# A change to a kernel

A Trainium2 kernel in raw Bass. Each change is traced through the code before it is run; then its result is given, and at the end why.

## The inputs

The reference program's inputs, by name, type and shape:

~~~text
L0_attn_hidden_states: float32 [1, 2048, 512]
L0_attn_q_w: float32 [512, 512]
L0_attn_q_b: float32 [512]
L0_attn_k_w: float32 [512, 512]
L0_attn_k_b: float32 [512]
L0_attn_v_w: float32 [512, 512]
L0_attn_v_b: float32 [512]
L0_attn_o_w: float32 [512, 512]
L0_attn_o_b: float32 [512]
L0_ffn_sw1: float32 [256, 512]
L0_ffn_swg: float32 [256, 512]
L0_ffn_sw2: float32 [512, 256]
L0_ffn_rw1: float32 [16, 256, 128]
L0_ffn_rwg: float32 [16, 256, 128]
L0_ffn_rw2: float32 [16, 128, 256]
L0_ffn_Wg: float32 [16, 512]
L0_ffn_Wdown: float32 [128, 512]
L0_ffn_Wup: float32 [512, 128]
L0_ffn_biases: float32 [16]
L1_attn_w_qkv: float32 [512, 1536]
L1_attn_w_out: float32 [512, 512]
L1_attn_q_gamma: float32 [32]
L1_attn_k_gamma: float32 [32]
L1_ffn_w_router: float32 [512]
L1_ffn_wq: float32 [512, 2048]
L1_ffn_bq: float32 [2048]
L1_ffn_wk: float32 [512, 1024]
L1_ffn_bk: float32 [1024]
L1_ffn_wv: float32 [512, 1024]
L1_ffn_bv: float32 [1024]
L1_ffn_wo: float32 [2048, 512]
L1_ffn_w_gate: float32 [512, 2048]
L1_ffn_w_up: float32 [512, 2048]
L1_ffn_w_down: float32 [2048, 512]
L1_ffn_ln1_w: float32 [512]
L1_ffn_ln2_w: float32 [512]
~~~

## The kernel

This version passes the check below. Parts that the changes do not touch are left out, as marked.

~~~python
from contextlib import ExitStack
import numpy as np
import concourse.bass as bass
from concourse import mybir
P = 128
F32 = mybir.dt.float32
F32R = mybir.dt.float32r
BF16 = mybir.dt.bfloat16
U32 = mybir.dt.uint32
I32 = mybir.dt.int32
ALU = mybir.AluOpType
ACT = mybir.ActivationFunctionType
AX = mybir.AxisListType.X
T = 2048
D = 512
NT = T // P
NC = D // P
TB = 512
NB = T // TB
BT = TB // P
BANK = 512
# ... lines 22 to 24 left out
H0, HD = 16, 32
# ... lines 26 to 29 left out
NS = SEL // P
NHQ, NHK, HDF = 16, 8, 128
INTER = 2048
def raw(ap):
    return ap.bitcast(F32)
class Chain:
    def __init__(self, eng, sem):
        self.eng, self.sem, self.n = eng, sem, 0
# ... lines 38 to 42 left out
    last = None
# ... lines 44 to 47 left out
        last = pe.matmul(out, al, bh, start=False, stop=stop and end, **kw)
    return last
def mm32(pe, out, parts, start=True, stop=True, **kw):
    last = None
    for n, (a, b) in enumerate(parts):
        last = pe.matmul(out, a, b, start=start and n == 0, stop=stop and n == len(parts) - 1, **kw)
# ... lines 54 to 57 left out
    def sb(self, name, shape, dt=F32):
        return self.stack.enter_context(self.nc.sbuf_tensor(self.tag + name, shape, dt))
# ... lines 60 to 98 left out
class SplitWeights:
    def __init__(self, G, M, tag, jobs, cols=1024, ring=2, stage=None, first=0, held=0):
        self.ring, self.first, self.held = ring, first, held
        self.w_in = [G.sem(f"{tag}w_in{n}") for n in range(ring)]
        self.w_hi, self.w_lo = G.sem(tag + "w_hi"), G.sem(tag + "w_lo")
        self.pieces, self.upto = [], []
        for hi, lo, src in jobs:
            chunks, n = src.shape[1], src.shape[2]
            step = max(1, min(chunks, cols // n))
            for c in range(0, chunks, step):
                part = slice(c * n, (c + step) * n)
                self.pieces.append((hi[:, part], lo[:, part], src[:, c:c + step, :]))
            self.upto.append(len(self.pieces))
        self.stage = stage or M.sb(tag + "stage", [P, ring, max(p[0].shape[1] for p in self.pieces)])
    def at(self, n):
        return self.stage[:, (n + self.first) % self.ring, 0:self.pieces[n][0].shape[1]]
    def load(self, queue, first=0, end=None):
        for n in range(first, len(self.pieces) if end is None else end):
            src = self.pieces[n][2]
            if n >= self.ring:
                queue.wait_ge(self.w_lo, n - self.ring + 1)
            queue.dma_start(self.at(n).rearrange("p (c n) -> p c n", c=src.shape[1]), src
                            ).then_inc(self.w_in[n % self.ring], 16)
    def high(self, act, first=0, end=None):
        for n in range(first, len(self.pieces) if end is None else end):
            hi = self.pieces[n][0]
            if n >= self.held:
                act.wait_ge(self.w_in[n % self.ring], 16 * ((n - self.held) // self.ring + 1))
            act.activation(hi, self.at(n), ACT.Copy).then_inc(self.w_hi, 1)
    def low(self, dve, first=0, end=None):
        for n in range(first, len(self.pieces) if end is None else end):
            hi, lo = self.pieces[n][:2]
            dve.wait_ge(self.w_hi, n + 1)
            dve.tensor_tensor(lo, self.at(n), raw(hi), ALU.subtract).then_inc(self.w_lo, 1)
    def ready(self, pe, job):
        pe.wait_ge(self.w_lo, self.upto[job])
def stage_keys(nc, G, I, S, weights):
# ... lines 136 to 144 left out
    G.wt_out = G.sem("kv_wtout")
# ... lines 146 to 151 left out
    with ExitStack() as stack:
        M = Memory(nc, stack, "kv_")
# ... lines 154 to 201 left out
        def _(pe):
# ... lines 203 to 235 left out
            for t in range(NT):
# ... lines 237 to 251 left out
                if t == GATES:
                    pe.wait_ge(p1, NB)
                    for n in range(NT):
                        cols = slice((n % BT) * P, (n % BT + 1) * P)
# ... lines 256 to 268 left out
        def _(act):
# ... lines 270 to 279 left out
            def high(t):
                act.wait_ge(xt_ready, t + 1)
                act.activation(xTh[:, :, t * P:(t + 1) * P], turned(t), ACT.Copy).then_inc(hi_ready, 1)
# ... lines 283 to 293 left out
            weights.high(act, 0, 2)
            high(0)
            high(1)
# ... lines 297 to 299 left out
            weights.high(act, 2, 4)
            for t in range(NT):
                if t in (1, 3):
                    root(2 + t // 2)
                if t < AHEAD:
                    high(2 * t + 2)
                    high(2 * t + 3)
                if t + 1 < AHEAD:
                    normal(2 * t + 4)
                if t in (0, 2):
                    weights.high(act, 4 + t // 2, 5 + t // 2)
# ... lines 311 to 320 left out
                if TURNED < t:
                    b = t - TURNED - 1
                    if b < NB:
                        act.wait_ge(wt_mm, b + 1)
                        act.activation(wT(b), pss[SMALL][0:EXPERTS, :], ACT.Copy).then_inc(wt_sb, 1)
            act.wait_ge(wt_mm, NB)
            act.activation(wT(NB - 1), pss[SMALL][0:EXPERTS, :], ACT.Copy).then_inc(wt_sb, 1)
        @block.vector
        def _(dve):
            chain = Chain(dve, link)
            def statistics(g):
                cols = slice(g * BT, (g + 1) * BT)
# ... lines 333 to 340 left out
            def scales(g):
                cols = slice(g * BT, (g + 1) * BT)
# ... lines 343 to 346 left out
            def low(t):
                dve.wait_ge(hi_ready, t + 1)
                cols = slice(t * P, (t + 1) * P)
                dve.tensor_tensor(xTl[:, :, cols], turned(t), raw(xTh[:, :, cols]), ALU.subtract).then_inc(lo_ready, 1)
# ... lines 351 to 382 left out
            weights.low(dve, 0, 2)
            low(0)
            low(1)
            statistics(1)
            scales(1)
            weights.low(dve, 2, 4)
            dve.wait_ge(bias_in, 48)
            for t in range(NT):
# ... lines 391 to 394 left out
                if t < AHEAD:
                    low(2 * t + 2)
                    low(2 * t + 3)
# ... lines 398 to 405 left out
                if t in (0, 2):
                    weights.low(dve, 4 + t // 2, 5 + t // 2)
# ... lines 408 to 415 left out
        G.sum_of = sum_of
# ... lines 417 to 424 left out
def stage_experts(nc, G, I, S):
    xl_mm, xl_hi, xl_lo = (G.sem("ex_" + n) for n in ("xl_mm", "xl_hi", "xl_lo"))
    w_in, wb_in = ([G.sem(f"ex_{n}{k}") for k in range(2)] for n in ("w_in", "wb_in"))
    w_hi, w_lo, g_mm, u_mm, rw_done = (G.sem("ex_" + n) for n in ("w_hi", "w_lo", "g_mm", "u_mm", "rw"))
# ... lines 429 to 434 left out
    with ExitStack() as stack:
        M = Memory(nc, stack, "ex_")
        xlh, xll = M.sb("xlh", [P, T], F32R), M.sb("xll", [P, T], F32R)
        wdh, wdl = G.wd
        queries = SplitWeights(G, M, "atw_", [(G.wqh[:, :], G.wql[:, :], I["qT"].rearrange("(c p) n -> p c n", p=P))],
# ... lines 440 to 447 left out
        G.acc = acc
# ... lines 449 to 454 left out
        def _(sp):
            def load(e, par, early):
                if not early:
                    sp.wait_ge(w_lo, e - 1)
                sp.dma_start(ws[:, par, :], I["ew"][bass.ds(e, 1), :, :].rearrange("a p n -> (a p) n")
                             ).then_inc(w_in[par], 16)
                if not early:
                    sp.wait_ge(rw_done, (e - 1) * U)
                sp.dma_start(wb[:, par, :], S.wscr[bass.ds(e, 1), :].rearrange("a n -> (a n)").partition_broadcast(P)
                             ).then_inc(wb_in[par], 16)
            load(0, 0, True)
            load(1, 1, True)
            with sp.Fori(1, EXPERTS // 2) as i:
                for par in range(2):
                    load(i * 2 + par, par, False)
            queries.load(sp)
        @block.tensor
        def _(pe):
            for b in range(NB):
                cols = slice(b * TB, (b + 1) * TB)
# ... lines 475 to 481 left out
            def gates(i, k):
                n = i * 2 * U + k
                par, b, half = where(k % (2 * U))
                if k % U == 0:
                    wait(pe, w_lo, i * 2 + k // U + 1)
# ... lines 487 to 518 left out
        def _(act):
            def latent(b):
                act.wait_ge(xl_mm, b + 1)
                act.activation(xlh[:, b * TB:(b + 1) * TB], acc[b][:, :], ACT.Copy).then_inc(xl_hi, 1)
            def split(i, e):
# ... lines 524 to 526 left out
                act.activation(wh[:, e % 2, :], ws[:, e % 2, :], ACT.Copy).then_inc(w_hi, 1)
# ... lines 528 to 532 left out
            def high(i, k):
                n = i * 2 * U + k
                act.wait_ge(h_done, n + 1)
                wait(act, down_done, n - RING + 1)
                act.activation(hh[:, k % RING, :], h[:, k % RING, :], ACT.Copy).then_inc(hh_done, 1)
# ... lines 538 to 543 left out
            def body(i, first, last):
                for k in range(2 * U):
                    high(i, k)
# ... lines 547 to 550 left out
                    if last and k in QUERIES_AT:
                        queries.high(act, QUERIES_AT.index(k), QUERIES_AT.index(k) + 1)
            looped(act, EXPERTS // 2, body)
        @block.gpsimd
        def _(pool):
            def split(i, e):
                n = i * 2 + e
                pool.wait_ge(w_hi, n + 1)
                pool.tensor_tensor(wl[:, e % 2, :], ws[:, e % 2, :], raw(wh[:, e % 2, :]), ALU.subtract).then_inc(w_lo, 1)
            def low(i, k):
                n = i * 2 * U + k
                pool.wait_ge(hh_done, n + 1)
                wait(pool, down_done, n - RING + 1)
                pool.tensor_tensor(hl[:, k % RING, :], h[:, k % RING, :], raw(hh[:, k % RING, :]), ALU.subtract
                                   ).then_inc(hl_done, 1)
            split(0, 0)
            def body(i, first, last):
                for k in range(2 * U):
                    low(i, k)
# ... lines 570 to 573 left out
        def _(dve):
# ... lines 575 to 580 left out
            for b in range(NB):
                cols = slice(b * TB, (b + 1) * TB)
                dve.wait_ge(xl_hi, b + 1)
                dve.tensor_tensor(xll[:, cols], acc[b][:, :], raw(xlh[:, cols]), ALU.subtract).then_inc(xl_lo, 1)
# ... lines 585 to 601 left out
            def body(i, first, last):
                for k in range(2 * U):
# ... lines 604 to 606 left out
                    if last and k in QUERIES_AT:
                        queries.low(dve, QUERIES_AT.index(k), QUERIES_AT.index(k) + 1)
            looped(dve, EXPERTS // 2, body)
def stage_attend0(nc, G, I):
# ... lines 611 to 614 left out
    G.u_mm = G.sem("o0_u_mm")
    acc_hi, acc_lo = G.sem("at_acc_hi"), G.sem("at_acc_lo")
    with ExitStack() as stack:
        M = Memory(nc, stack, "at_")
        qh, ql = G.wqh, G.wql
        weights = SplitWeights(G, M, "o0s_", [
            (h[:, :], l[:, :], I[n + "T"].rearrange("(c p) n -> p c n", p=P))
            for n, (h, l) in (("sw1", G.sw["sw1"]), ("swg", G.sw["swg"]), ("o", (qh, ql)))], cols=D, ring=NC, stage=G.stage)
# ... lines 623 to 641 left out
        def _(sp):
            sp.dma_start(qb[:, :], I["q_b"]).then_inc(b_in, 16)
            weights.load(sp)
        @block.tensor
        def _(pe):
            def queries(b, groups):
                cols = slice(b * TB, (b + 1) * TB)
# ... lines 649 to 664 left out
            def shared_part(half, name):
                wh, wl = G.sw[name]
                cols = [slice(c * HID + half * P, c * HID + half * P + P) for c in range(NC)]
# ... lines 668 to 712 left out
        def _(act):
            for b in range(NB):
                act.activation(G.acch[:, b * TB:(b + 1) * TB], G.acc[b][:, :], ACT.Copy).then_inc(acc_hi, 1)
# ... lines 716 to 718 left out
            def high(n):
                act.wait_ge(qp_done, n + 1)
                wait(act, a_mm, n - NC + 1)
                act.activation(feature(n)[0], G.X[:, n, :], ACT.Copy).then_inc(qh_done, 1)
            def features(b):
                for g in range(NC):
                    n = b * NC + g
                    if b > 0:
                        high(n - NC)
# ... lines 728 to 735 left out
            for b in range(NB):
                if b + 1 < NB:
                    features(b + 1)
                else:
                    for g in range(NC):
                        high(b * NC + g)
                for g in range(NC):
                    n = b * NC + g
                    if b == NB - 1 and 1 <= g <= 2:
                        weights.high(act, cuts[b] + g - 1, cuts[b] + g)
                    act.wait_ge(zs_mm, n + 1)
                    wait(act, at_done, n - 1)
                    act.activation(zs[:, n % 2, :], G.ps[n % 2][:, :], ACT.Copy).then_inc(zs_sb, 1)
                if b < NB - 1:
                    if cuts[b] == shared:
                        act.wait_ge(q_mm, UN)
                    weights.high(act, cuts[b], cuts[b + 1])
        @block.gpsimd
        def _(pool):
# ... lines 755 to 762 left out
            pool.tensor_tensor(kvl[:, :, :], G.kvb[:, :, :], raw(kvh[:, :, :]), ALU.subtract).then_inc(kv_lo, 1)
# ... lines 764 to 776 left out
            for n in range(UN):
                pool.wait_ge(qh_done, n + 1)
                hi, lo = feature(n)
                pool.tensor_tensor(lo, G.X[:, n, :], raw(hi), ALU.subtract).then_inc(ql_done, 1)
        @block.vector
        def _(dve):
            chain = Chain(dve, link)
            for b in range(NB):
                cols = slice(b * TB, (b + 1) * TB)
                dve.wait_ge(acc_hi, b + 1)
                dve.tensor_tensor(G.accl[:, cols], G.acc[b][:, :], raw(G.acch[:, cols]), ALU.subtract).then_inc(acc_lo, 1)
# ... lines 788 to 794 left out
            for b in range(NB):
# ... lines 796 to 805 left out
                dve.scalar_tensor_tensor(zz[:, b % 2, :], raw(zh[:, :]), second[:, :], zi[:, :], ALU.mult, ALU.add
# ... lines 807 to 809 left out
                for g in range(NC):
                    n = b * NC + g
                    if b == NB - 1 and 1 <= g <= 2:
                        weights.low(dve, cuts[b] + g - 1, cuts[b] + g)
# ... lines 814 to 816 left out
                if b < NB - 1:
                    weights.low(dve, cuts[b], cuts[b + 1])
def stage_output0(nc, G, I, S):
    names = ("r", "t", "h", "hh", "hl", "ath", "atl", "o_mm", "x1")
    r_done, t_done, h_done, hh_done, hl_done, ath_done, atl_done, o_mm, x1_done = (G.sem("o0_" + n) for n in names)
# ... lines 822 to 830 left out
    with ExitStack() as stack:
        M = Memory(nc, stack, "o0_")
        w = dict(G.sw, o=(G.wqh, G.wql))
        jobs = []
        for name, src, cols in (("sw2", "sw2T", 2 * D), ("up", "wupT", D)):
            w[name] = (M.sb(name + "h", [P, cols], F32R), M.sb(name + "l", [P, cols], F32R))
            jobs.append((w[name][0][:, :], w[name][1][:, :], I[src].rearrange("(c p) n -> p c n", p=P)))
        jobs.append((G.qw[:, 0, :], G.qw[:, 1, :], I["w_qkv"][:, 0:D].rearrange("(c p) n -> p c n", p=P)))
        weights = SplitWeights(G, M, "o0w_", jobs, cols=D, ring=NC, stage=G.stage)
# ... lines 840 to 853 left out
        def split(b, g):
            cols = slice(b * TB, (b + 1) * TB)
# ... lines 856 to 868 left out
        def _(sp):
            weights.load(sp, 0, NC)
# ... lines 871 to 880 left out
            def key_weights(c):
                n = PIECES + c
                sp.wait_ge(weights.w_lo, n - NC + 1)
                sp.dma_start(G.stage[:, n % NC, :], I["w_qkv"][c * P:(c + 1) * P, D:2 * D]).then_inc(k_in[c], 16)
            load_x(0)
            load_x(1)
            for t in range(NT):
                if t >= 1:
                    store(t - 1)
                if 1 <= t < NT - 1:
                    load_x(t + 1)
                if t == 1:
                    weights.load(sp, NC, None)
# ... lines 894 to 899 stand in the diff
                sp.wait_ge(xn_stored[n], 16 * len(range(n, NT, RING)))
        @block.gpsimd
        def _(pool):
            pool.wait_ge(b_in, 16)
            def biased(t):
# ... lines 905 to 918 left out
        def _(pe):
            def shared(b):
                cols = slice(b * TB, (b + 1) * TB)
# ... lines 922 to 929 left out
            def output(t):
# ... lines 931 to 936 left out
                rows = slice(k * P, (k + 1) * P)
# ... lines 938 to 943 left out
                parts += [((G.acch[:, t * P:(t + 1) * P], G.accl[:, t * P:(t + 1) * P]), cut("up", D, 0, 0, D))]
                mm3(pe, G.ps[4 + t % 2][:, :], parts, start=False).then_inc(o_mm, 1)
# ... lines 946 to 977 left out
        def _(act):
# ... lines 979 to 984 left out
            def highs(n):
                b, half = n // 2, n % 2
                act.wait_ge(h_done, n + 1)
                wait(act, o_mm, (b - 1) * BT)
                act.activation(hsh[:, b % 2, half, :], r[n % 2], ACT.Copy).then_inc(hh_done, 1)
            def attended(b, groups):
                if groups:
                    act.wait_ge(u_mm, 4 * (b + 1))
                for g in groups:
                    act.activation(split(b, g)[0], G.X[:, b * NC + g, :], ACT.Copy).then_inc(ath_done, 1)
# ... lines 995 to 1005 left out
            def key_high(c):
                act.wait_ge(k_in[c], 16)
                if c == 0:
                    act.wait_ge(o_mm, NT)
                act.activation(G.acch[:, c * D:(c + 1) * D], G.stage[:, (PIECES + c) % NC, :], ACT.Copy).then_inc(kh_done, 1)
            def high(t):
                act.wait_ge(xt_ready, t + 1)
                act.activation(G.xTh[:, :, t * P:(t + 1) * P], G.ps[6 + t % 2].rearrange("p (c n) -> p c n", c=NC),
                               ACT.Copy).then_inc(hi_ready, 1)
# ... lines 1015 to 1021 left out
            weights.high(act, 0, QUERIES)
            highs(2)
            for t in range(NT):
                b, k = t // BT, t % BT
                if t >= 2:
                    high(t - 2)
# ... lines 1028 to 1032 left out
                for n in pieces_at(b, k):
                    act.wait_ge(u_mm, 4 * NB)
                    weights.high(act, n, n + 1)
                attended(b + 1, groups_at(b, k))
            high(NT - 2)
            high(NT - 1)
# ... lines 1039 to 1041 left out
        def _(dve):
# ... lines 1043 to 1047 left out
            def lows(n):
                b, half = n // 2, n % 2
                dve.wait_ge(hh_done, n + 1)
                dve.tensor_tensor(hsl[:, b % 2, half, :], r[n % 2], raw(hsh[:, b % 2, half, :]), ALU.subtract
                                  ).then_inc(hl_done, 1)
            def attended(b, groups):
                for g in groups:
                    dve.wait_ge(ath_done, b * NC + g + 1)
                    hi, lo = split(b, g)
                    dve.tensor_tensor(lo, G.X[:, b * NC + g, :], raw(hi), ALU.subtract).then_inc(atl_done, 1)
            def total(t):
                dve.wait_ge(o_mm, t + 1)
# ... lines 1060 to 1068 left out
            def scales(t):
                s = slice(t % 2, t % 2 + 1)
# ... lines 1071 to 1075 left out
            def low(t):
                dve.wait_ge(hi_ready, t + 1)
                cols = slice(t * P, (t + 1) * P)
                dve.tensor_tensor(G.xTl[:, :, cols], G.ps[6 + t % 2].rearrange("p (c n) -> p c n", c=NC),
                                  raw(G.xTh[:, :, cols]), ALU.subtract).then_inc(lo_ready, 1)
            def key_low(c):
                dve.wait_ge(kh_done, c + 1)
                part = slice(c * D, (c + 1) * D)
                dve.tensor_tensor(G.accl[:, part], G.stage[:, (PIECES + c) % NC, :], raw(G.acch[:, part]), ALU.subtract
# ... lines 1085 to 1099 left out
            weights.low(dve, 0, QUERIES)
            lows(2)
            dve.memset(G.score[:, :], 0.0)
            for t in range(NT):
# ... lines 1104 to 1106 left out
                if t >= 2:
                    low(t - 2)
# ... lines 1109 to 1115 left out
                for n in pieces_at(b, k):
                    weights.low(dve, n, n + 1)
                attended(b + 1, groups_at(b, k))
            low(NT - 2)
            low(NT - 1)
            for c in range(NC):
                key_low(c)
            score(NT - 1)
            dve.wait_ge(kl_done, NC)
            dve.wait_ge(sc_done, NT)
def stage_qkv(nc, G, I, S):
# ... lines 1127 to 1145 stand in the diff
        y, t1, t2 = (M.sb(n, [P, 2, D]) for n in ("y", "t1", "t2"))
        yh, yl = M.sb("yh", [P, 2, 2, NC, P], F32R), M.sb("yl", [P, 2, 2, NC, P], F32R)
        vs = M.sb("vs", [P, 2, H0, 2 * HD])
        scores = G.kvb[0:NT, 0, :]
        vbuf = [vs[:, t % 2, :, :] for t in range(NT - 1)] + [t1[:, :, :].rearrange("p k (h d) -> p (k h) d", d=2 * HD)]
# ... lines 1151 to 1153 left out
        def store_heads(queue, t, k):
            for part, turned in enumerate((yh, yl)):
                queue.dma_start(S.qk[k, part, :, t * P:(t + 1) * P].rearrange("(g p) t -> p g t", p=P),
                                raw(turned[:, t % 2, k, :, :])).then_inc(qk_out[t % 2], 16)
        block = stack.enter_context(nc.Block())
        @block.sync
        def _(sp):
            def first_pair(b):
                for k in range(2):
                    sp.wait_ge(qk_out[k], 64 * (2 * b + 2))
                cols = slice(b * TB, (b + 1) * TB)
                for dst, which in ((G.q0, 0), (G.k0, 1)):
                    for n, part in enumerate((0, which, 1 - which)):
                        sp.dma_start(raw(dst[n * HD:(n + 1) * HD, :, cols]),
                                     S.qk[which, part, 0:2 * HD, cols].rearrange("(h d) t -> d h t", h=2)
                                     ).then_inc(first_in, 16)
            def store_values(t):
                sp.wait_ge(v_sb, t + 1)
                sp.dma_start(S.v[:, :, t, :].rearrange("r p n -> p r n"),
                             vbuf[t].rearrange("p (r h) n -> p r (h n)", h=2)).then_inc(v_out[t % 2], 16)
# ... lines 1174 to 1180 stand in the diff
                for k in range(2 if t < NT - 1 else 1):
                    if k == 0:
                        sp.wait_ge(hl_done, 2 * (t + 1) - (t == NT - 1))
                    store_heads(sp, t, k)
                if t == BT:
                    sp.wait_ge(score_sb, 1)
                    sp.dma_start(S.score.rearrange("(t p) -> t p", p=P), scores).then_inc(score_out, 16)
# ... lines 1188 to 1194 left out
            sp.wait_ge(first_in, 96 * (NB - 1))
            sp.wait_ge(score_out, 16)
        @block.tensor
        def _(pe):
            def x(t, c):
                cols = slice(t * P, (t + 1) * P)
# ... lines 1201 to 1204 left out
            def transposes(t):
                for k in range(2):
                    pe.wait_ge(y_done, 2 * t + k + 1)
                    wait(pe, hl_done, 2 * (t - 1) + k + 1)
                    if t == 0 and k == 1:
                        pe.wait_ge(score_sb, 1)
# ... lines 1211 to 1217 left out
            def keys(t):
                if t >= 2:
                    pe.wait_ge(sum_done, 2 * (t - 2) + 2)
                product(t, "k", 2 * (t % 2) + 1).then_inc(k_mm, 1)
            def values(t):
# ... lines 1223 to 1229 stand in the diff
                else:
                    product(t, "v", 4 + t % 2).then_inc(v_mm, 1)
            pe.transpose(G.ps[7][0:NT, 0:P], G.score[:, :], G.ident[:, :]).then_inc(score_mm, 1)
            keys(0)
# ... lines 1234 to 1250 left out
        def _(act):
            def high(t):
                for k in range(2):
                    act.wait_ge(yt_mm, 2 * t + k + 1)
                    if t >= 2:
                        act.wait_ge(qk_out[t % 2], 64 * (t // 2))
                    act.activation(yh[:, t % 2, k, :, :], G.ps[6 + k].rearrange("p (g n) -> p g n", g=NC),
                                   ACT.Copy).then_inc(hh_done, 1)
# ... lines 1259 to 1261 left out
                elif t >= 2:
                    act.wait_ge(q_mm, t - 1)
                wait(act, ms_done, t)
                act.activation(sq[:, k, :], G.ps[2 * (t % 2) + k], ACT.Square).then_inc(sq_done, 1)
# ... lines 1266 to 1271 stand in the diff
                    act.wait_ge(ones_done, 3)
                elif t >= 2:
                    act.wait_ge(v_out[t % 2], 16 * (t // 2))
                act.activation(vbuf[t][:, :, 0:HD], G.ps[4 + t % 2].rearrange("p (h d) -> p h d", h=H0),
# ... lines 1276 to 1286 stand in the diff
            value(0)
            root(1)
            high(0)
            squares(2, 0)
            squares(2, 1)
            value(1)
            root(2)
            high(1)
            for t in range(3, NT):
# ... lines 1296 to 1298 left out
                high(t - 1)
# ... lines 1300 to 1302 left out
            high(NT - 1)
# ... lines 1304 to 1308 left out
        def _(pool):
            pool.wait_ge(tab_in, 48)
# ... lines 1311 to 1316 left out
            for t in range(NT):
# ... lines 1318 to 1324 left out
                if t == NT // 2:
                    pool.wait_ge(y_done, 2 * (t + 1))
                    pool.memset(raw(G.k0[3 * HD:3 * HD + 2, :, :]), 1.0).then_inc(ones_done, 1)
# ... lines 1328 to 1330 left out
        def _(dve):
            chain = Chain(dve, link)
            def low(t):
                for k in range(2):
                    dve.wait_ge(hh_done, 2 * t + k + 1)
                    dve.tensor_tensor(yl[:, t % 2, k, :, :], G.ps[6 + k].rearrange("p (g n) -> p g n", g=NC),
                                      raw(yh[:, t % 2, k, :, :]), ALU.subtract).then_inc(hl_done, 1)
# ... lines 1338 to 1346 left out
            def turned(t, k):
# ... lines 1348 to 1353 left out
                                  tab[:, k, 0, t, :].unsqueeze(1).to_broadcast([P, H0, HD]), ALU.mult)
                for m in range(2):
                    sin = tab[:, k, 1, t, m * half:(m + 1) * half].unsqueeze(1).to_broadcast([P, H0, half])
                    last = dve.tensor_tensor(r4[:, :, m * half:(m + 1) * half],
                                             q4[:, :, (1 - m) * half:(2 - m) * half], sin, ALU.mult)
# ... lines 1359 to 1369 stand in the diff
                turned(t, 0)
                means(t)
                turned(t, 1)
                inverses(t)
                low(t - 1)
            low(NT - 1)
# ... lines 1376 to 1397 left out
def stage_attend1(nc, G, I, S):
# ... lines 1399 to 1413 left out
    w_in, w_hi, w_lo, on, ohi = (G.sem("l1_" + n) for n in ("w_in", "w_hi", "w_lo", "on", "ohi"))
    first_in, far_ones = G.sem("l1_first_in"), G.sem("l1_far_ones")
    nm_done, mh_done, cut_done = G.sem("l1_nm"), G.sem("l1_mh"), G.sem("l1_cut")
    sr_in, iota_done, se_link, sel_done, pos_mm, oh_done, pick_mm = (G.sem("se_" + n) for n in (
        "sr_in", "iota", "link", "sel", "pos_mm", "oh", "pick_mm"))
    PR = 4
    LEAD = 37
    PLACES, PICKS = 4, 8
# ... lines 1422 to 1433 stand in the diff
        sr, junk, same = G.out_o1[:, :, :].rearrange("p g n -> p (g n)"), M.sb("junk", [P, 2, T], BF16), M.sb("same", [P, 2, P])
        count, rank, sel = M.sb("count", [P, NT, 3]), M.sb("rank", [P, NT]), M.sb("sel", [P, NT], BF16)
        place, numi, ordi = M.sb("place", [P, NT]), M.sb("numi", [P, NT], I32), M.sb("ordi", [P, SEL], I32)
        order, before = M.sb("order", [P, SEL]), M.sb("before", [P, P])
# ... lines 1438 to 1444 stand in the diff
            par, b = (u // NB) % 2, u % NB
            pair = i * 2 + u // NB
            return par, b, pair * KEYS + keys_before[b], pair * CHUNKS + chunks_before[b], pair * NB + b
        @block.sync
        def _(sp):
            def load(pair, par, early):
                if not early:
                    sp.wait_ge(av_mm, (pair - 1) * KEYS)
                rows = bass.ds(pair * 2 * HD, 2 * HD)
                for dst, which, sem in ((q, 0, q_in[par]), (k, 1, k_in[par])):
                    for n, part in enumerate((0, which, 1 - which)):
                        sp.dma_start(raw(dst[par][n * HD:(n + 1) * HD, :, :]),
                                     S.qk[which, part, rows, :].rearrange("(h d) t -> d h t", h=2)).then_inc(sem, 16)
                load_values(pair, par)
# ... lines 1459 to 1461 left out
            def store(unit_no, pair, b):
                sp.wait_ge(o_sb, unit_no + 1)
                for h in range(2):
                    rows = slice(h * 2 * HD, h * 2 * HD + HD)
                    sp.dma_start(S.o[bass.ds(pair * 2 * HD + h * HD, HD), b * TB:(b + 1) * TB], ob[rows, b % 2, :]
                                 ).then_inc(o_out[b % 2], 16)
                    one = slice(h * 2 * HD + HD, h * 2 * HD + HD + 1)
                    sp.dma_start(S.den[b, bass.ds(pair * 2 + h, 1), :], ob[one, b % 2, :]
                                 ).then_inc(o_out[b % 2], 16)
            for n in range(2):
                sp.wait_ge(G.qk_out[n], 64 * NT // 2)
                sp.wait_ge(G.v_out[n], 16 * NT // 2)
            load_values(0, 0)
            cols = slice((NB - 1) * TB, T)
            for dst, which in ((q, 0), (k, 1)):
                for n, part in enumerate((0, which, 1 - which)):
                    sp.dma_start(raw(dst[0][n * HD:(n + 1) * HD, :, cols]),
                                 S.qk[which, part, 0:2 * HD, cols].rearrange("(h d) t -> d h t", h=2)
                                 ).then_inc(first_in, 16)
            load(1, 1, True)
            sp.dma_start(sr[:, :], S.score.partition_broadcast(P)).then_inc(sr_in, 16)
            load_routed_qkv(sp, G, I)
            def body(i, first, last):
                for u in range(2 * NB):
# ... lines 1486 to 1504 left out
                    if b == NB - 1 and not last:
                        load(i * 2 + 2 + par, par, False)
# ... lines 1507 to 1560 left out
        def _(pe):
            def maximum(i, n):
# ... lines 1563 to 1568 left out
                if kind == "chunk":
                    _, _, _, m, c, k0, k1 = sequence[n]
                    if h == 0 and m == 0 and c == 0:
                        if par == 0 and isinstance(i, int) and i == 0:
                            if b == NB - 1:
                                pe.wait_ge(first_in, 96)
# ... lines 1575 to 1581 left out
                else:
                    pe.wait_ge(m_done, no + 1)
                    for m in range(BT):
                        last = pe.matmul(bank[0:HD + 2, m * P:(m + 1) * P], mrow[:, m, 0:HD + 2], G.identr[:, :],
# ... lines 1586 to 1666 left out
        def _(pool):
            for n in range(2):
                pool.wait_ge(G.v_out[n], 16 * NT // 2)
# ... lines 1670 to 1689 left out
            pool.memset(raw(k[1][K3:KM, :, :]), 1.0).then_inc(far_ones, 1)
# ... lines 1691 to 1698 left out
        def _(act):
# ... lines 1700 to 1710 left out
            def output(i, u):
# ... lines 1712 to 1715 left out
                act.activation(ob[:, b % 2, :], G.ps[4], ACT.Copy).then_inc(o_sb, 1)
            def i_at_least(i, u, n):
                return not isinstance(i, int) or i * 2 * NB + u >= n
            def rows(i, n):
                u, kind, h = sequence[n][:3]
                if kind == "rows":
                    par, b, _, _, no = unit(i, u)
                    act.wait_ge(mr_mm, no + 1)
                    for h in range(2):
                        act.activation(q[par][K3:KM, h, b * TB:(b + 1) * TB], G.ps[5 + n % MB][h * HD:h * HD + 2, :],
                                       ACT.Copy).then_inc(mr_sb, 1)
            for at in due(0, -1, False):
                rows(*at)
            def body(i, first, last):
                for u in range(2 * NB):
                    for j in range(0, len(plans[u % NB].keys), 2):
# ... lines 1732 to 1739 left out
                        if last and u == 2 * NB - 1 and j == len(plans[u % NB].keys) - 2:
                            for g in range(NC):
                                act.wait_ge(on, g + 1)
                                act.activation(G.out_oh[:, g, :], G.out_o[:, g, :], ACT.Copy).then_inc(ohi, 1)
                        if last and u == NB + 1 and j < 4:
                            half = slice(j // 2 * 2 * D, (j // 2 + 1) * 2 * D)
                            act.wait_ge(w_in, 16)
                            act.wait_ge(av_mm, (PAIRS - 1) * KEYS)
                            act.activation(G.out_wh[:, half], wraw[:, j:j + 2, :].rearrange("p c n -> p (c n)"),
                                           ACT.Copy).then_inc(w_hi, 1)
                if last:
                    output(i, 2 * NB - 1)
            looped(act, PAIRS // 2, body)
# ... lines 1753 to 1760 stand in the diff
            dve.tensor_copy(edges[:, 0:P], G.upper[:, :]).then_inc(kones, 1)
            dve.wait_ge(kones, 1)
            def reduce(i, n):
                if sequence[n][1] == "rows":
# ... lines 1765 to 1771 left out
                if diag or edge:
                    dve.memset(carry[:, n % 4, :], 0.0)
                    masked = edges[:, BANK + P - width:BANK + P] if diag else edges[:, 0:width]
                    dve.tensor_tensor_reduce(cutoff[:, n % 4, 0:width], G.ps[5 + n % MB][:, 0:width], masked, 1.0, NEG,
                                             ALU.add, ALU.max, mx[:, h, m, c:c + 1]).then_inc(a_red, 1)
                else:
                    dve.reduce_max(mx[:, h, m, c:c + 1], G.ps[5 + n % MB][:, 0:width], axis=AX).then_inc(a_red, 1)
                if chunks_upto[n] == (u // NB) * CHUNKS + chunks_before[u % NB] + plans[u % NB].chunks:
                    negate(i, u)
            def negate(i, u):
# ... lines 1782 to 1784 left out
                dve.tensor_reduce(nm[:, :, :], mx[:, :, :, 0:pieces], AX, ALU.max, negate=True).then_inc(nm_done, 1)
                dve.wait_ge(nm_done, no + 1)
                wait(dve, mr_mm, no)
                rows = mrow[:, :, :].rearrange("p m (h n) -> p h m n", h=2)
                dve.tensor_copy(rows[:, :, :, 0:1], nm[:, :, :].unsqueeze(3)).then_inc(mh_done, 1)
                dve.wait_ge(mh_done, no + 1)
                dve.tensor_tensor(rows[:, :, :, 1:2], nm[:, :, :].unsqueeze(3), raw(rows[:, :, :, 0:1]),
                                  ALU.subtract).then_inc(m_done, 1)
# ... lines 1793 to 1825 left out
            for at in due(0, -1, False):
                if at[1] == MB:
                    chain.done(dve.tensor_copy(mrow[:, :, :].rearrange("p m n -> p (m n)"), edges[:, P:P + BT * 2 * HD]))
                reduce(*at)
            def body(i, first, last):
                for u in range(2 * NB):
# ... lines 1832 to 1838 left out
                    if last and u == 2 * NB - 2:
                        for n in range(2):
                            half = slice(n * 2 * D, (n + 1) * 2 * D)
                            dve.wait_ge(w_hi, n + 1)
                            dve.tensor_tensor(G.out_wl[:, half], wraw[:, 2 * n:2 * n + 2, :].rearrange("p c n -> p (c n)"),
                                              raw(G.out_wh[:, half]), ALU.subtract).then_inc(w_lo, 1)
                        dve.wait_ge(den_in, 16)
                        dve.reciprocal(dn[:, :], dn[:, :]).then_inc(rden, 1)
                    if last and u == 2 * NB - 1:
# ... lines 1848 to 1853 left out
                        for g in range(NC):
                            dve.wait_ge(ohi, g + 1)
                            dve.tensor_tensor(G.out_ol[:, g, :], G.out_o[:, g, :], raw(G.out_oh[:, g, :]), ALU.subtract)
# ... lines 1857 to 1898 left out
def stage_output1(nc, G, I, S, R, out):
    ohi, olo, on, o_mm, res, link = (G.sem("o1_" + n) for n in ("hi", "lo", "on", "mm", "res", "link"))
# ... lines 1901 to 1906 left out
    with ExitStack() as stack:
        M = Memory(nc, stack, "o1_")
        dn = M.sb("dn", [P, 2 * H0 * TB // P])
        o_at = nc.sbuf_base
# ... lines 1911 to 1913 left out
        oh = [G.out_oh] + [nc.alloc_sbuf_tensor_at(f"o1_oh{b}", [P, NC, TB], F32R, offset=G.qw_at + (b % 2) * half)
                           for b in range(1, NB)]
        ol = [G.out_ol, nc.alloc_sbuf_tensor_at("o1_ol1", [P, NC, TB], F32R, offset=G.out_o1_at)]
        ol += [nc.alloc_sbuf_tensor_at(f"o1_ol{b}", [P, NC, TB], F32R, offset=o_at + (b - 2) * half)
# ... lines 1918 to 1921 left out
        def _(sp):
            def values(b):
                cols = slice(b * TB, (b + 1) * TB)
# ... lines 1925 to 1963 left out
        def _(act):
            def high(b, g):
                act.wait_ge(on, (b - 1) * NC + g + 1)
                if b >= 3:
                    act.wait_ge(o_mm, (b - 1) * BT)
                act.activation(oh[b][:, g, :], o[b][:, g, :], ACT.Copy).then_inc(ohi, 1)
            for t in range(NT):
                b, k = t // BT, t % BT
                if b + 1 < NB:
                    high(b + 1, k)
# ... lines 1974 to 1978 left out
        def _(dve):
# ... lines 1980 to 1986 left out
            def low(b, g):
                dve.wait_ge(ohi, (b - 1) * NC + g + 1)
                dve.tensor_tensor(ol[b][:, g, :], o[b][:, g, :], raw(oh[b][:, g, :]), ALU.subtract).then_inc(olo, 1)
            dve.wait_ge(den_in, 16)
            dve.reciprocal(dn[:, :], dn[:, :]).then_inc(rden, 1)
            for t in range(NT):
# ... lines 1993 to 2000 left out
                dve.wait_ge(o_mm, t + 1)
                dve.wait_ge(r_in[t % R.ROWS], 16 * (t // R.ROWS + 1))
                dve.tensor_tensor(r[:, t % R.ROWS, :], G.ps[t % BANKS], r[:, t % R.ROWS, :], ALU.add).then_inc(res, 1)
                if b + 1 < NB:
                    low(b + 1, k)
        @block.tensor
        def _(pe):
            for t in range(NT):
                b, k = t // BT, t % BT
                wait(pe, res, t - BANKS + 1)
                rows = slice(k * P, (k + 1) * P)
# ... lines 2012 to 2017 left out
                last.then_inc(o_mm, 1)
# ... lines 2019 to 2028 left out
def stage_routed(nc, G, I, R, out):
# ... lines 2030 to 2032 left out
    names = ("s_mm", "nm", "p", "pn", "pt_mm", "pt", "av_mm", "o", "wo_mm", "x1", "gu_mm", "sig", "m", "dn_mm", "delta", "gate")
# ... lines 2034 to 2037 left out
    QU, KU = FQ // BANK, FK // BANK
    HB = BANK // HDF
    NF = INTER // P
    scale = 1.0 / float(np.sqrt(HDF))
    with ExitStack() as stack:
        M = Memory(nc, stack, "ro_")
# ... lines 2044 to 2055 left out
        qb, t1, y = (M.sb(n, [P, 2, BANK]) for n in ("qb", "t1", "y"))
        nm, ssum, rsum = (M.sb(n, [P, 3, NS]) for n in ("nm", "ssum", "rsum"))
# ... lines 2058 to 2093 left out
        def _(pe):
# ... lines 2095 to 2101 left out
            def values(n):
                u, m = vunits[n]
                wait(pe, v_done, n - 1)
                mm32(pe, G.ps[4 + n % 2], [(hT[:, c, m * P:(m + 1) * P], wv[:, c, u * BANK:(u + 1) * BANK])
                                           for c in range(NC)]).then_inc(v_mm, 1)
            for n, (w, off, u, m, dst) in enumerate(units):
# ... lines 2108 to 2110 left out
                mm32(pe, G.ps[n % 2], [(hT[:, c, m * P:(m + 1) * P], w[:, c, u * BANK:(u + 1) * BANK])
# ... lines 2112 to 2134 left out
            def attend(h):
                pe.wait_ge(pt_done, h + 1)
                wait(pe, o_done, h - 1)
                cols = slice((h * NHK // NHQ) * HDF, (h * NHK // NHQ + 1) * HDF)
# ... lines 2139 to 2174 left out
        def _(act):
            def rotated(n):
                w, off, u, m, dst = units[n]
                act.wait_ge(yt_mm, n + 1)
                act.activation(dst[:, u * HB:(u + 1) * HB, m * P:(m + 1) * P],
                               G.ps[2 + n % 2].rearrange("p (h n) -> p h n", h=HB), ACT.Copy).then_inc(yt_done, 1)
            for n in range(len(units)):
                rotated(n)
            def probabilities(h):
                for m in range(NS):
# ... lines 2185 to 2187 left out
                    act.activation(pr[:, h % 3, m * P:(2 * m + 1) * P], G.ps[SB[h % 3]][:, m * P:(2 * m + 1) * P], ACT.Exp,
                                   bias=nm[:, h % 3, m:m + 1], scale=scale,
                                   accum_out=ssum[:, h % 3, m:m + 1]).then_inc(p_done, 1)
            def spread(h):
                act.wait_ge(pt_mm, h + 1)
                wait(act, av_mm, h - 1)
                act.activation(pt[:, h % 2, :], G.ps[2 + h % 2][:, 0:3 * P], ACT.Copy).then_inc(pt_done, 1)
            def output(h):
                act.wait_ge(av_mm, h + 1)
                act.activation(oT[:, h, :], G.ps[4 + h % 2][:, 0:SEL], ACT.Copy).then_inc(o_done, 1)
# ... lines 2198 to 2213 left out
        def _(dve):
            chain = Chain(dve, link)
            dve.wait_ge(b_in[0], 16)
            for n, (w, off, u, m, dst) in enumerate(units):
# ... lines 2218 to 2221 left out
                a = off + u * BANK
                dve.tensor_tensor(qb[:, n % 2, :], G.ps[n % 2], bias[:, a:a + BANK], ALU.add).then_inc(qb_done, 1)
# ... lines 2224 to 2236 left out
            for n, (u, m) in enumerate(vunits):
                dve.wait_ge(v_mm, n + 1)
                dve.tensor_tensor(v[:, m, u * BANK:(u + 1) * BANK], G.ps[4 + n % 2],
                                  bias[:, FQ + FK + u * BANK:FQ + FK + (u + 1) * BANK], ALU.add).then_inc(v_done, 1)
            def maxima(h):
                dve.wait_ge(s_mm, h + 1)
                wait(dve, p_done, NS * (h - 2))
                for m in range(NS):
                    dve.tensor_reduce(nm[:, h % 3, m:m + 1], G.ps[SB[h % 3]][:, m * P:(2 * m + 1) * P], AX, ALU.max, negate=True
# ... lines 2246 to 2248 left out
                dve.tensor_scalar(nm[:, h % 3, :], nm[:, h % 3, :], scale, None, ALU.mult).then_inc(nm_done, NS)
            def normalised(h):
                dve.wait_ge(p_done, NS * (h + 1))
                chain.done(dve.reciprocal(rsum[:, h % 3, :], ssum[:, h % 3, :]))
                for m in range(NS):
                    cols = slice(m * P, (2 * m + 1) * P)
# ... lines 2255 to 2273 left out
            dve.tensor_tensor(x1[:, :, :], x1[:, :, :], xs[:, :, :], ALU.subtract).then_inc(x1_done, 1)
# ... lines 2275 to 2292 left out
class Globals:
    def __init__(self, nc, stack):
        self.nc, self.stack = nc, stack
        M = Memory(nc, stack)
        self.banks = stack.enter_context(nc.psum_tensor("banks", [P, 8, BANK], F32))
# ... lines 2298 to 2308 left out
    def sem(self, name):
        self.sems.append(self.nc.alloc_semaphore(name=name))
        return self.sems[-1]
    def lasting_sem(self, name):
        return self.nc.alloc_semaphore(name=name)
# ... lines 2314 to 2317 left out
def program(nc, I, out):
    S = Scratch(nc)
    with ExitStack() as stack:
        G = Globals(nc, stack)
        stage_constants(nc, G)
        with ExitStack() as features:
# ... lines 2324 to 2328 left out
            with ExitStack() as keys:
# ... lines 2330 to 2334 left out
                weights = SplitWeights(G, MK, "kv_", [
                    (G.kvw[n][0], G.kvw[n][1], I[src].rearrange("(c p) n -> p c n", p=P))
                    for n, src in (("k", "kT"), ("v", "vT"), ("g", "wgT"), ("d", "wdT"))], ring=4)
                stage_keys(nc, G, I, S, weights)
            with ExitStack() as tokens:
# ... lines 2340 to 2346 stand in the diff
                G.qw = ML.far("qw", [P, 2, NC * D], F32R)
                G.qw_at = nc.sbuf_top
                G.stage = ML.far("stage", [P, NC, D])
                G.stage_at = nc.sbuf_top
                G.sw = {n: tuple(G.qw[:, part, k * NC * HID:(k + 1) * NC * HID] for part in range(2))
# ... lines 2352 to 2360 left out
        with ExitStack() as routed:
            G.WA = Memory(nc, routed).sb("WA", [P, NC * (NHQ + 2 * NHK) * HDF])
            G.out_o1_at = nc.sbuf_base
# ... lines 2364 to 2366 left out
            G.out_wh = nc.alloc_sbuf_tensor_at("out_wh", [P, NC * D], F32R, offset=q0_at)
            G.out_wl = nc.alloc_sbuf_tensor_at("out_wl", [P, NC * D], F32R, offset=q0_at + half)
            G.out_o = nc.alloc_sbuf_tensor_at("out_o", [P, NC, TB], F32, offset=k0_at)
            G.out_z = nc.alloc_sbuf_tensor_at("out_z", [P, NC, TB], F32, offset=k0_at + half)
            G.out_ol = nc.alloc_sbuf_tensor_at("out_ol", [P, NC, TB], F32R, offset=k0_at)
            G.out_oh = nc.alloc_sbuf_tensor_at("out_oh", [P, NC, TB], F32R, offset=G.stage_at)
# ... lines 2373 to 2387 left out
LAYOUT = {
# ... lines 2389 to 2404 left out
    "w_qkv": lambda a: a["L1_attn_w_qkv"],
# ... lines 2406 to 2429 left out
~~~

## The check

Each version is built for the chip and then run in the instruction-level simulator with its race detector on. The run must end, and the outputs must be finite and agree with the reference within bounds. A version can fail by a data race, a semaphore race, a deadlock, NaN or inf, wrong values, a read of memory that it has not written, or a refusal by the build. The simulator fills memory that was never written with NaN and refuses most reads of bytes that still belong to an earlier tile.

## Change 1, to the kernel above

~~~diff
--- before.py
+++ after.py
@@ -894,6 +894,8 @@
                 if t >= NT - 2:
                     for c in ((0, 1, 2), (3,))[t - NT + 2]:
                         key_weights(c)
+            sp.wait_ge(o_mm, NT)
+            sp.dma_start(G.vraw[:, :, :], I["w_qkv"][:, 2 * D:3 * D].rearrange("(c p) n -> p c n", p=P)).then_inc(G.vraw_in, 16)
             store(NT - 1)
             sp.wait_ge(r_stored, NT * 16)
             for n in range(RING):
@@ -1127,19 +1129,16 @@
     names = ("q_mm", "k_mm", "v_mm", "sq", "ms", "sd", "rs", "sum", "t2", "y", "yt_mm", "hh", "hl", "v_sb", "link", "tables", "ones")
     q_mm, k_mm, v_mm, sq_done, ms_done, sd_done, rs_done, sum_done, t2_done, y_done, yt_mm, hh_done, hl_done, v_sb, link, tables, ones_done = (
         G.sem("qkv_" + n) for n in names)
-    tab_in, first_in, score_mm, score_sb, score_out = (
-        G.sem("qkv_" + n) for n in ("tab_in", "first_in", "score_mm", "score_sb", "score_out"))
+    tab_in, first_in, score_mm, score_sb, score_out, vwh_done, vwl_done = (
+        G.sem("qkv_" + n) for n in ("tab_in", "first_in", "score_mm", "score_sb", "score_out", "vwh", "vwl"))
     qk_out, v_out = ([G.lasting_sem(f"qkv_{n}{k}") for k in range(2)] for n in ("qk_out", "v_out"))
     G.qk_out, G.v_out = qk_out, v_out
     with ExitStack() as stack:
         M = Memory(nc, stack, "qkv_")
         assert nc.sbuf_base == G.acch_at
-        M.sb("key_room", [P, 2, NC * D], F32R)
-        w = {"k": (G.acch, G.accl), "v": (M.sb("vh", [P, NC * D], F32R), M.sb("vl", [P, NC * D], F32R))}
+        M.sb("room", [P, 4, NC * D], F32R)
+        w = {"k": (G.acch, G.accl), "v": (G.wql, G.wqh)}
         w["q"] = G.qw[:, 0, :], G.qw[:, 1, :]
-        weights = SplitWeights(G, M, "qkvw_", [
-            (w[n][0][:, :], w[n][1][:, :], I["w_qkv"][:, k * D:(k + 1) * D].rearrange("(c p) n -> p c n", p=P))
-            for k, n in ((2, "v"),)], cols=D, ring=NC, stage=G.stage)
         tab = M.sb("tab", [P, 2, 2, NT, HD])
         sq = M.sb("sq", [P, 2, D])
         ms, sd, rs = M.sb("ms", [P, 2, H0]), M.sb("sd", [P, 2, H0]), M.sb("rs", [P, 2, 2, H0])
@@ -1174,7 +1173,6 @@
             for k, n in enumerate(("cos32", "sin32")):
                 sp.dma_start(cs[k], I[n].rearrange("(t p) d -> p t d", p=P)).then_inc(tab_in, 16)
             sp.dma_start(gam, I["gammas"].partition_broadcast(P)).then_inc(tab_in, 16)
-            weights.load(sp)
             for t in range(NT):
                 if t == NT - 1:
                     store_values(t - 1)
@@ -1223,7 +1221,7 @@
                 wait(pe, v_sb, t - 1)
                 if t == 0:
                     for c in range(NC):
-                        pe.wait_ge(weights.w_lo, c + 1)
+                        pe.wait_ge(vwl_done, c + 1)
                         last = mm3(pe, G.ps[4], [(x(0, c), (w["v"][0][:, c * D:(c + 1) * D], w["v"][1][:, c * D:(c + 1) * D]))],
                                    start=c == 0, stop=c == NC - 1)
                     last.then_inc(v_mm, 1)
@@ -1266,6 +1264,8 @@
             def root(t):
                 act.wait_ge(ms_done, t + 1)
                 act.activation(sd[:, :, :], ms[:, :, :], ACT.Sqrt).then_inc(sd_done, 1)
+            def value_high(c):
+                act.activation(G.wql[:, c * D:(c + 1) * D], G.vraw[:, c, :], ACT.Copy).then_inc(vwh_done, 1)
             def value(t):
                 act.wait_ge(v_mm, t + 1)
                 if t == NT - 1:
@@ -1276,11 +1276,14 @@
                                ACT.Copy).then_inc(v_sb, 1)
             act.wait_ge(score_mm, 1)
             act.activation(scores, G.ps[7][0:NT, 0:P], ACT.Copy).then_inc(score_sb, 1)
+            act.wait_ge(G.vraw_in, 16)
+            for c in range(2):
+                value_high(c)
             squares(0, 0)
             squares(0, 1)
-            weights.high(act, 0, 2)
             root(0)
-            weights.high(act, 2, NC)
+            for c in range(2, NC):
+                value_high(c)
             squares(1, 0)
             squares(1, 1)
             act.wait_ge(ones_done, 1)
@@ -1359,11 +1362,17 @@
                 last.then_inc(t2_done, 1)
                 dve.wait_ge(t2_done, 2 * t + k + 1)
                 dve.tensor_tensor(t2[:, k, :], t2[:, k, :], t1[:, k, :], ALU.add).then_inc(sum_done, 1)
+            def value_low(c):
+                part = slice(c * D, (c + 1) * D)
+                dve.wait_ge(vwh_done, c + 1)
+                dve.tensor_tensor(G.wqh[:, part], G.vraw[:, c, :], raw(G.wql[:, part]), ALU.subtract).then_inc(vwl_done, 1)
+            for c in range(2):
+                value_low(c)
             means(0)
-            weights.low(dve, 0, 2)
+            for c in range(2, NC):
+                value_low(c)
             dve.wait_ge(tables, 2)
             turned(0, 0)
-            weights.low(dve, 2, NC)
             inverses(0)
             turned(0, 1)
             for t in range(1, NT):
@@ -1422,12 +1431,14 @@
     MB = 3
     with ExitStack() as stack:
         M = Memory(nc, stack, "l1_")
+        edges, cutoff, carry = M.sb("edges", [P, BANK + P]), G.stage, M.sb("carry", [P, 4, 1])
+        mx, nm = M.sb("mx", [P, 2, BT, 3]), M.sb("nm", [P, 2, BT])
+        M.sb("aligned", [P, 4])
         q, k = [G.q0, M.sb("q", [P, 2, T], F32R)], [G.k0, M.sb("k", [P, 2, T], F32R)]
         v0_at = nc.sbuf_base
         v = [M.sb(f"v{par}", [P, NT, 2, 2 * HD]) for par in range(2)]
         wraw = nc.alloc_sbuf_tensor_at("l1_wraw", [P, NC, D], F32, offset=v0_at)
         pt = nc.alloc_sbuf_tensor_at("l1_pt", [P, PR, 2, TB], F32, offset=G.qw_at)
-        mx, nm = M.sb("mx", [P, 2, BT, 3]), M.sb("nm", [P, 2, BT])
         mrow = M.sb("mrow", [P, BT, 2 * HD], F32R)
         ob = M.sb("ob", [P, 2, TB])
         dn = M.sb("dn", [P, 2 * H0 * TB // P])
@@ -1438,7 +1449,6 @@
         onehot, number = junk[:, :, :].rearrange("p a (b n) -> p (a b) n", n=SEL), M.sb("number", [P, NT, 2], BF16)
         onesb, parti = M.sb("onesb", [P, P], BF16), M.sb("parti", [P, NT], I32)
         picked = M.sb("picked", [P, NS, 2])
-        edges, cutoff, carry = M.sb("edges", [P, BANK + P]), G.stage, M.sb("carry", [P, 4, 1])
         turn = M.sb("turn", [P, 2])
         block = stack.enter_context(nc.Block())
         def unit(i, u):
@@ -1753,8 +1763,6 @@
         @block.vector
         def _(dve):
             chain = Chain(dve, link)
-            for n in range(2):
-                dve.wait_ge(G.v_out[n], 16 * NT // 2)
             dve.memset(edges[:, P:BANK], 0.0)
             dve.memset(mx[:, :, :, :], NEG)
             dve.tensor_copy(edges[:, BANK:BANK + P], G.lower[:, :])
@@ -2340,7 +2348,10 @@
                 MX = Memory(nc, tokens)
                 G.acch_at = nc.sbuf_base
                 G.acch, G.accl = MX.sb("acch", [P, T], F32R), MX.sb("accl", [P, T], F32R)
+                wqh_at = nc.sbuf_base
                 G.wqh, G.wql = MX.sb("wqh", [P, NC * D], F32R), MX.sb("wql", [P, NC * D], F32R)
+                G.vraw = nc.alloc_sbuf_tensor_at("vraw", [P, NC, D], F32, offset=wqh_at)
+                G.vraw_in = G.lasting_sem("vraw_in")
                 stage_experts(nc, G, I, S)
                 latent.close()
                 G.X = MX.sb("tokens", [P, NT, D])
~~~

### Trace

1. The diff in order.
 - Output0 SP queue: after the `t` loop, `sp.wait_ge(o_mm, NT)`, then a DMA of the third column block of `w_qkv` into `G.vraw`, incrementing `G.vraw_in` by 16.
 - Qkv set-up: semaphores `vwh_done` and `vwl_done` are added; `room` [P, 4, 2048] replaces `key_room`, `vh`, `vl`; `w["v"]` becomes `(G.wql, G.wqh)`; the `SplitWeights` is dropped.
 - Qkv SP: `weights.load(sp)` goes.
 - Qkv PE: `values(0)` waits on `vwl_done`.
 - Qkv ACT: `value_high(c)` is added, with a wait on `G.vraw_in`.
 - Qkv DVE: `value_low(c)` is added, two before `means(0)` and two after.
 - Attend1: `edges`, `carry`, `mx`, `nm` and a 16-byte filler `aligned` come before `q`, `k`, `v`.
 - Attend1 DVE: the two waits on `G.v_out` go.
 - Program: `G.vraw` is placed at `wqh_at`, and `G.vraw_in` is a lasting semaphore.

2. Is `wqh` free when the new DMA writes it? In output0 `w["o"] = (G.wqh, G.wql)` is read by the products of `output(t)`, whose last matmul does `.then_inc(o_mm, 1)`. There are NT = 16 of them. The Trainium skill's TensorE page says matmuls start and complete in program order, so `o_mm` at 16 covers every earlier read. The DMA is behind `sp.wait_ge(o_mm, NT)`. Size: [P, 4, 512] fp32 is 8192 bytes, exactly `wqh` with 2048 elements. The neighbour `wql` is not touched.

3. Can that wait stall SP? Everything SP issues afterwards is the new DMA, `store(NT - 1)` and closing waits. The loads, `key_weights` and `store(0)` to `store(14)` are issued before it. `o_mm` 16 needs `output(15)`, which cannot need the store of its own row tile. ACT's `key_high(0)` already waits for the same value. No cycle is visible.

4. Do the old names still hold the bytes in qkv? The assertion `nc.sbuf_base == G.acch_at` remains. `acch`, `accl`, `wqh`, `wql` are four consecutive allocations of 8192 bytes, and `room` reserves 4 x 8192 = 32768. Earlier, `key_room` (16384) and two 8192 buffers also took 32768, so `tab` and everything after keep their addresses. `room` is never accessed by its own name. Nothing allocated later can fall on `vraw`.

5. Who writes before the first read? `vraw` is written by the DMA across the stage boundary. ACT does `act.wait_ge(G.vraw_in, 16)` before `value_high(0)`. A lasting semaphore keeps its count over the stage change, and 16 is the full increment of its only DMA, so the data has landed. `value_high(c)` writes `wql` columns c*512 to c*512+511 and raises `vwh_done` to c+1. DVE waits for c+1, subtracts, and writes `wqh` at the same columns.

6. `value_low` writes over its own input, because `vraw[:, c, :]` and `wqh[:, part]` are the same bytes. Could ACT still read them? Its read of chunk c finished before `vwh_done` reached c+1. Within DVE the output address equals the input address element by element. The overlap that the skill's VectorE page warns about is partial overlap in a two-port mode; this is an exact overlap with two tensor inputs. It gives `vraw - wql`, the wanted low part. Order of the pair: `w["v"][0]` is `wql` (high) and `w["v"][1]` is `wqh` (low), as used by `mm3`.

7. Does the new order deadlock? ACT: `score_mm` (PE's first transpose), `vraw_in`, high 0 and 1, squares, `root(0)`, high 2 and 3. DVE: low 0 and 1 need `vwh_done` 1 and 2, issued before the squares. `means(0)` follows and feeds `root(0)`. Low 2 and 3 need `vwh_done` 3 and 4, after `root(0)`, which needs only `ms_done` 1. PE's `values(0)` waits for `vwl_done` 1 to 4. The squares need the k and q products; in the earlier order the low parts came only after `means(0)`, so those products already came before `values(0)`. No cycle. `weights.load` had four pieces in a ring of four, so no ring wait goes with it.

8. Attend1 space: `edges` 640 x 4 = 2560, `carry` 16, `mx` 96, `nm` 32, `aligned` 16, together 2720 bytes, or 85 x 32. The filler is 16 bytes, which is negligible.

9. What did the removed `v_out` waits protect? The stores read `vbuf`, that is `vs` and, for t = 15, `t1`. In qkv: room 32768, tab 8192, sq 4096, ms, sd and rs 512; then `y` 45568, `t1` 49664, `t2` 53760, `yh` 57856, `yl` 66048, `vs` 74240 to 82432. If attend1's memory starts about 8 KiB past `acch_at` (`WA` is 64 KiB, and `out_o1` comes before it; the exact lines are left out), the old `edges` sat near 77 KB, inside `vs`. That explains the wait. Now `edges`, `carry`, `mx`, `nm` sit at about 8192 to 10912, in the old `accl`, which only qkv's PE read. `cutoff` is `G.stage`, no longer used in qkv.

10. Another early DVE write is `mrow`, copied when `at[1] == MB`. On that estimate it is at 8192 + 2720 + 49152 = 60064 to 61088: outside `t1` and `vs`, so no v store reads it. It falls in `yh` slot 0, whose t = 14 stores count on `qk_out`. Before, it was at about 57472 to 58496, partly in `yh` as well, and the DVE waits named only `v_out`. Does anything order it with `qk_out`? SP waits for all of `qk_out` before the later loads; what PE awaits before the first maxima is partly in left-out lines, and so is the exact base. This stays open as a risk, not a shown fault.

11. Other early writers: SP loads `q`, `k`, `v` after waiting on both `qk_out` and `v_out`. Pool keeps its own `v_out` waits, and `k[1]` lands at about 27296 to 43680, over `room`, `tab` and part of `sq`, not over a store's source. `wraw` follows `v0_at`, so it moves with `v`.

12. Weighing. The value-weight path is ordered at each link, and the moved buffers leave the region of the v stores. The riskiest new access is the in-place `value_low` on bytes a DMA from the preceding stage wrote; `act.wait_ge(G.vraw_in, 16)` with `dve.wait_ge(vwh_done, c + 1)` closes it. The residual risk is a race on `mrow` against late head stores. The forecast is a pass.

Verdict before the run: it passes the check (chance of passing: 71 in 100).

### Result

The version failed with a data race.

~~~text
RaceCondition: Single-core race (core 0)
WRITE(l1_mrow) without proper synchronization with prior op READ(qkv_yh) that updates qkv_qk_out0 to 496, but this WRITE only waited on qkv_qk_out0 >= 448 since its last clear or decrement (16 increments before that are not counted). The prior op is SDMA packets on HWDGE queue of SP (qSPDynamicHW) engines 0,1,2,3,4,5,6,7,8,9,10,11,12,13,14,15 (#217 on engine 0).
Prior Instruction I-5715 :  SP DMACopy out=[dt.float32@layer1_qk_set+2098944:[[2048, 128], [262144, 4], [1, 128]]] in=[dt.float32@qkv_yh_set+512:[[2048, 128], [128, 4], [1, 128]]] queue=qSPDynamicHW mode=Copy oob_is_err=True cce_op=AluOpType.bypass single_packet=False ant_dge_precooked=True  update:S[qkv_qk_out0]+=16
Current Instruction I-12762 : DVE TensorCopy out=[dt.float32r@l1_mrow_set:[[256, 128], [1, 256]]] in=[dt.float32@l1_edges_set+128:[[640, 128], [1, 256]]]  update:S[l1_link]++1
~~~

## Why change 1 failed

Another version passed the same check. Against the failing version:

~~~diff
--- before.py
+++ after.py
@@ -1433,13 +1433,13 @@
         M = Memory(nc, stack, "l1_")
         edges, cutoff, carry = M.sb("edges", [P, BANK + P]), G.stage, M.sb("carry", [P, 4, 1])
         mx, nm = M.sb("mx", [P, 2, BT, 3]), M.sb("nm", [P, 2, BT])
+        mrow = M.sb("mrow", [P, BT, 2 * HD], F32R)
         M.sb("aligned", [P, 4])
         q, k = [G.q0, M.sb("q", [P, 2, T], F32R)], [G.k0, M.sb("k", [P, 2, T], F32R)]
         v0_at = nc.sbuf_base
         v = [M.sb(f"v{par}", [P, NT, 2, 2 * HD]) for par in range(2)]
         wraw = nc.alloc_sbuf_tensor_at("l1_wraw", [P, NC, D], F32, offset=v0_at)
         pt = nc.alloc_sbuf_tensor_at("l1_pt", [P, PR, 2, TB], F32, offset=G.qw_at)
-        mrow = M.sb("mrow", [P, BT, 2 * HD], F32R)
         ob = M.sb("ob", [P, 2, TB])
         dn = M.sb("dn", [P, 2 * H0 * TB // P])
         sr, junk, same = G.out_o1[:, :, :].rearrange("p g n -> p (g n)"), M.sb("junk", [P, 2, T], BF16), M.sb("same", [P, 2, P])
~~~

The reported read is the store of tile 14's turned keys. `qkv_yh` offset 512 is slot 0, k = 1, and the destination remainder 1792 is 14 × 128. Each even tile adds 64 to `qkv_qk_out0`, so tiles 0 to 12 give 448; this store is the third of tile 14, reaching 496. The 448 that DVE holds matches ACT's `act.wait_ge(qk_out[t % 2], 64 * (t // 2))` at t = 14. Nothing makes DVE wait for tile 14's own stores before it copies `edges` into `mrow`, which lies over those `yh` bytes.

The removed `dve.wait_ge(G.v_out[n], 16 * NT // 2)` had covered this indirectly. `store_values(14)` is issued on SP at t = NT - 1, after tile 14's `store_heads`. The message puts the head store on engines 0 to 15; by the Trainium skill's DMA page a 128-partition store likewise uses 16, and a later descriptor's completion guarantees that an earlier one on that engine's queue has finished reading.

The repair allocates `mrow` beside `nm`, by estimate in the old `accl`, whose key products end before DVE's last sums. That cures the overlap rather than silencing the check. A chip could be harmed: DVE may overwrite `yh` before the DMA reads it, corrupting stored keys (not run).

The trace in hindsight. Step 10 reached the place and stopped: it put `mrow` at "60064 to 61088" in `yh` slot 0, noted that those stores "count on `qk_out`", then left it "a risk, not a shown fault". By its own layout `yh` slot 0, k = 1 is 59904 to 61952, exactly the reported tile.

The slip behind it is step 9, which asked only which bytes the v stores read ("the stores read `vbuf`") and concluded that moving `edges` made the waits needless. Step 10 repeats this with "the DVE waits named only `v_out`". It was not checked what else a full `v_out` count implies. `if t == NT - 1:` with `store_values(t - 1)`, after tile 14's `store_heads` on the same queue, shows that the waits also covered tile 14's reads of `yh`.

Step 12's remark that the moved buffers "leave the region of the v stores" holds for `edges`, but it says nothing of `mrow`, which was not moved to the front and still lay over `yh`, the source of the head stores. Step 12 also named the in-place `value_low` as the riskiest new access, when that was the unguarded `mrow` copy. Steps 2 to 7 stand.

To carry over. When a wait on a DMA semaphore is removed, list every earlier transfer on that queue and its engines whose reads the wait also covered, then check each buffer the engine writes early in the next stage against those transfers' sources, not only the buffers the change moves.
